# A change to a kernel

A Trainium2 kernel in raw Bass. Each change is traced through the code before it is run; then its result is given, and at the end why.

## The inputs

From the reference program:

~~~python
kernel_name = 'mk_cond_resid_d2_seqx_r2_2d6c65'
~~~

The reference program's inputs, by name, type and shape:

~~~text
x: float32 [16, 512, 512]
cond_1024: float32 [16, 512]
L0_cond_base_up: float32 [512, 512]
L0_cond_base_down: float32 [512, 512]
L0_cond_ln_gamma: float32 [512]
L0_cond_ln_beta: float32 [512]
L0_cond_W1: float32 [512, 512]
L0_cond_bias1: float32 [512]
L0_cond_W2: float32 [512, 16384]
L0_cond_bias2: float32 [16384]
L1_cond_Wx: float32 [512, 512]
L1_cond_Wh: float32 [512, 512]
L1_cond_b: float32 [512]
~~~

## The kernel

This version passes the check below. Parts that the changes do not touch are left out, as marked.

~~~python
from contextlib import ExitStack
import concourse.bass as bass
from concourse import mybir
P = 128
F32 = mybir.dt.float32
F32R = mybir.dt.float32r
F16 = mybir.dt.float16
U32 = mybir.dt.uint32
ALU = mybir.AluOpType
ACT = mybir.ActivationFunctionType
AX = mybir.AxisListType
RANK = 8
LN_EPS = 1e-5
PARTS = 2
H_SCALE = 2.0 ** 15
W_TOP = 2.0 ** 14
W_LEAST = 2.0 ** -26
GROUPS = 2
REPS = 2
HI, LO = 0, 1
PASSES = ((HI, HI), (HI, LO), (LO, HI))
BULK_BANKS = 6
IDLE_MM = 3
BANK_U = 0
BANK_MID = (1, 2, 3, 1)
BANK_V = 0
BANK_OUT = (2, 3, 1, 2)
BANK_XW = (4, 5, 1, 3)
BANK_ROW = 4
BANK_UP = (3, 2, 1, 3)
BANK_COND = 5
BANK_W1 = 4
BANK_SCALE = 0
COLG = 4
BANK_IDLE = 0
SQ = 32
WARM_MM = 12
def portions(costs, shares):
    total, out, i, at = sum(costs), [], 0, 0.0
    for n in range(len(shares)):
        first, end = i, total * sum(shares[:n + 1]) / sum(shares)
        while i < len(costs) and at + costs[i] / 2 <= end:
            at += costs[i]
            i += 1
        out.append((first, i if n < len(shares) - 1 else len(costs)))
    return out
def first_items(kt):
    items = [(m, k, p) for m in range(kt - 1) for k in range(kt) for p in range(len(PASSES))]
    items += [(m, g, -1 - w) for m in range(kt - 1) for g in range(GROUPS) for w in (HI, LO)]
    items += [(kt - 1, k, p) for k in range(kt) for p in range(len(PASSES))]
    return items + [(kt - 1, g, -1 - w) for g in range(GROUPS) for w in (HI, LO)]
def first_xw_items(kt):
    def part(pair, k):
        return [(m, k, p) for m in pair for p in range(len(PASSES))]
    early, late = (0, 1), (2, 3)
    items = [it for pair in (early, late) for k in range(kt - 1) for it in part(pair, k)]
    return items + part(early, kt - 1) + part(late, kt - 1)
def dense_items(kt, rank):
    main = [[(m, k, p) for k in range(kt) for p in range(len(PASSES))] for m in range(kt)]
    low = [[(m, g, -1 - w) for g in range(GROUPS) for w in (HI, LO)] for m in range(kt)]
    if rank:
        items = main[0] + main[1] + low[0] + main[2][:6] + low[1] + main[2][6:] + low[2] + main[3] + low[3]
        return items
    else:
        items = main[0][:9] + main[1][:9] + main[0][9:] + main[1][9:]
    for m in range(2, kt):
        items += main[m]
    return items
FIRST_SLOT = -21
XT_AT = (-21, -17, -8, -7)
XHI_AT = (-20, -16, -7, -6)
XLO_AT = (-6, -5, -4, -3)
X1LO_SLOT = (18, 20, 22, 23)
U_SLOT = (-2, -2, -2, -1)
V_SLOT = (10, 10, 10, 11)
MID_SLOTS = (-1, (0.6,) + (1,) * 10)
OUT_SLOTS = (11, (0.6,) + (1,) * 10)
XW_SLOTS = (22, (1,) * 8)
Y_SLOT = (3, 4, 7, 9)
STREAM = 40
UP3_AT, STATE_AT, SCALE_AT = 1, 1, 2
WH_HI_AT, WH_LO_AT = 2, 3
WX_HI_AT, WX_LO_AT = 28, 29
NEXT_ACT = {35: range(-21, -9), 39: range(-9, 0)}
NEXT_DVE = {35: range(-21, -9), 39: range(-9, 0)}
def build(nc: bass.Bass, x, cond, down, up, gamma, beta, w1, bias1, w2, bias2, wx, wh, b, y):
    B, T, D = x.shape
    KT = D // P
    TC = 512 // B
    NC = T // TC
    HT = KT // 2
    COLS = B * TC
    GB = B // GROUPS
    GC = GB * TC
    QUARTER = D * RANK
    W2C = P * RANK
    HALVES = 2 * 4 * KT
    HK = KT // 2
    WCOLS = W2C // COLG
    assert COLS == 512 and GB * RANK * REPS == P and NC % 2 == 0 and KT == 4 and TC == 32
    with ExitStack() as ctx:
        def sb(name, shape, dt=F32):
            return ctx.enter_context(nc.sbuf_tensor(name, shape, dt))
        def psum(name, shape, dt=F32):
            return ctx.enter_context(nc.psum_tensor(name, shape, dt))
        def sem(name):
            return ctx.enter_context(nc.semaphore(name))
        down_s = sb("down_s", [P, 2, KT, D], F32R)
        up_s = sb("up_s", [P, 2, KT, D], F32R)
        wx_s = sb("wx_s", [P, 2, KT, D], F32R)
        wh_s = sb("wh_s", [P, PARTS, KT, D], F16)
        a2_s = sb("a2_s", [P, KT, GROUPS, P], F32R)
        b1_s = sb("b1_s", [P, KT, GROUPS, P], F32R)
        b2_s = sb("b2_s", [P, 2, GROUPS, D], F32R)
        a1_s = sb("a1_s", [P, 2, GROUPS, D], F32R)
        RING = 4
# ... lines 117 to 120 left out
        x1 = [work[:, s, :].rearrange("p (k n) -> p k n", k=KT) for s in (5, 0, 1)]
        up_f, down_f, wx_f = [work[:, s, :].rearrange("p (k n) -> p k n", k=KT) for s in range(3)]
        wh_f = work[:, RING + 1, :].rearrange("p (k n) -> p k n", k=KT)
        act_x = sb("act_x", [P, 2, KT, COLS], F32R)
        act_s = sb("act_s", [P, 2, KT, COLS], F32R)
        mid_s = sb("mid_s", [P, 2, KT, COLS], F32R)
        gel = sb("gel", [P, 2, COLS])
        both = sb("both", [P // 2, COLS])
        rank = sb("rank", [P // 2, COLS])
        rank_s = sb("rank_s", [P, COLS], F32R)
        mask = sb("mask", [P // 2, COLS], U32)
        mask_b = sb("mask_b", [P, 2, GB])
        mask_i = sb("mask_i", [P, GB], U32)
        ident = sb("ident", [P, P])
        z = sb("z", [P, KT, B])
        hf = sb("hf", [P, 4, KT, B])
# ... lines 137 to 151 left out
        cn = gel[0:B]
# ... lines 153 to 158 left out
        fac = sb("fac", [P, 2, GROUPS, REPS, GB, RANK])
        rec = psum("rec", [P, 2, 512])
        R = [rec[:, f, 0:HT * (PARTS + 1) * B].rearrange("p (m j b) -> p m j b", m=HT, j=PARTS + 1) for f in range(2)]
        bulk = psum("bulk", [P, BULK_BANKS, 512])
# ... lines 163 to 196 left out
        fac_hi = sem("fac_hi")
# ... lines 198 to 200 left out
        fac_done = sem("fac_done")
        fac_tr = sem("fac_tr")
        fac_split = sem("fac_split")
        x_tr = sem("x_tr")
        u_mm = sem("u_mm")
        mid_mm = sem("mid_mm")
        v_mm = sem("v_mm")
# ... lines 208 to 210 left out
        y_done = sem("y_done")
        xhi_done = sem("xhi_done")
        xlo_done = sem("xlo_done")
        rank_low = sem("rank_low")
        rank_sum = sem("rank_sum")
        rank_sel = sem("rank_sel")
        rank_rnd = sem("rank_rnd")
        rank_done = sem("rank_done")
        gel_done = sem("gel_done")
        mid_done = sem("mid_done")
        x1_done = sem("x1_done")
        x1hi_done = sem("x1hi_done")
# ... lines 223 to 231 left out
        W2_TILES = [(q, dt) for q in (2, 3, 1, 0) for dt in range(KT)]
        LAST = len(W2_TILES) - 1
        UP_ENTRY, DOWN_ENTRY, W2_ENTRY = 0, 1, 2
        WX_ENTRY = HALVES + 2 - 4
        def arrived(eng, e):
            eng.wait_ge(ring_in[e % RING], 16 * (e // RING + 1))
        def w2_entry(i):
            e = W2_ENTRY + i
            return e if e < WX_ENTRY else e + 1
        def turned(n):
            return rec[:, n % 2, 512 - GROUPS * P:512]
        def turned_count(n):
            return (n % 8) - 3 if n < 8 else (n - 12) + 5
        def factor_views(n):
            q, dt = W2_TILES[n]
            if q in (1, 2):
                return (fac[:, n % 2, :, 0].rearrange("p g b r -> p g (b r)"),
                        (b1_s if q == 1 else a2_s)[:, dt].rearrange("p g (s n) -> p s g n", s=2))
            return (turned(n).rearrange("p (g n) -> p g n", g=GROUPS),
                    (a1_s if q == 0 else b2_s)[:, :, :, dt * P:(dt + 1) * P])
        def need(eng, s, n):
            if not isinstance(n, int) or n > 0:
                eng.wait_ge(s, n)
        def rows(a, c, k):
            return a[:, c * TC:(c + 1) * TC, k * P:(k + 1) * P].rearrange("b t (i q) -> i t b q", q=SQ)
        def move_y(eng, c, k, i):
            eng.dma_start(rows(y, c, k)[i], yn[i * SQ:(i + 1) * SQ, c % 2, :, k, :]).then_inc(y_out, 16)
        IN_OUT = 16 * KT * P // SQ
        block = ctx.enter_context(nc.Block())
        def stage_plan(items, by_slot):
            ends = {max(i for i, it in enumerate(items) if it[0] == m): m for m in range(KT)}
            starts = {min(i for i, it in enumerate(items) if it[0] == m): m for m in range(KT)}
            at = {m: next(r for r, part in by_slot.items() if i in part) for i, m in ends.items()}
            return items, by_slot, starts, ends, at
        def plan(rank, first, shares):
            items = dense_items(KT, rank)
            parts = portions([1 if p >= 0 else 0.5 for _, _, p in items], shares)
            return stage_plan(items, {first + n: range(*part) for n, part in enumerate(parts)})
        def cuts(first, at):
            return {first + n: range(a, e) for n, (a, e) in enumerate(zip((0,) + at, at))}
        def follow(s, x1lo):
            s["gel"] = [s["mid"][-1][m] for m in range(KT)]
            s["mlo"] = [r + 1 for r in s["gel"]]
            s["x1"] = [s["out"][-1][m] for m in range(KT)]
            s["x1hi"] = [r + 1 for r in s["x1"]]
            s["x1lo"] = x1lo
            s["xwev"] = [s["xw"][-1][m] for m in range(KT)]
            s["xt"], s["xhi"], s["xlo"] = XT_AT, XHI_AT, XLO_AT
            for e in "uv":
                s[e + "b"] = s[e][-1]
                s[e + "a"], s[e + "sel"], s[e + "lo"] = [s[e][-1] + j for j in (1, 2, 3)]
            return s
        STEADY = {"u": U_SLOT, "v": V_SLOT, "mid": plan(True, *MID_SLOTS), "out": plan(True, *OUT_SLOTS),
                  "xw": plan(False, *XW_SLOTS)}
        STEADY = follow(STEADY, X1LO_SLOT)
        def at_slots(items, slots, sizes):
            by_slot, a = {}, 0
            for r, size in zip(slots, sizes):
                by_slot[r] = range(by_slot[r].start if r in by_slot else a, a + size)
                a += size
            assert a == len(items)
            return stage_plan(items, by_slot)
        FIRST = {"u": (10,) * KT, "v": (25,) * KT,
                 "mid": at_slots(first_items(KT), (7, 8, 9, 11, 13, 14, 17, 19, 21), (6, 6, 6, 6, 6, 6, 12, 12, 4)),
                 "out": at_slots(first_items(KT), (23, 24, 26, 26, 27, 28, 30, 32, 33, 34, 36),
                                 (6, 6, 6, 6, 6, 6, 4, 4, 4, 12, 4)),
                 "xw": at_slots(first_xw_items(KT), (33, 35, 37, 37, 38, 38, 39, 39), (6,) * 8),
                 "xt": (5, 5, 6, 6), "xhi": (5, 6, 6, 7), "xlo": (6, 6, 7, 7),
                 "ub": 11, "ua": 12, "usel": 13, "ulo": 14, "gel": (17, 18, 19, 22), "mlo": (18, 19, 20, 22),
                 "vb": 25, "va": 26, "vsel": 27, "vlo": 28, "x1": (31, 33, 34, 37), "x1hi": (32, 33, 34, 37),
                 "x1lo": (32, 34, 35, 38), "xwev": (40,) * KT}
        def sched(n):
            return STEADY if n else FIRST
        def tile_at(at, t):
            return [m for m in range(KT) if at[m] == t]
        def run_chunks(dense_slot, chunk, ahead):
            for r in ahead:
                dense_slot(1, r)
            for c in range(NC):
                chunk(c)
        @block.sync
        def _(sp):
            sp.dma_start(cn[:, 0, :], cond).then_inc(cond_in, 16)
            sp.dma_start(w1_f, w1.rearrange("(k p) n -> p k n", p=P)).then_inc(w1_in, 16)
            def load(e):
# ... lines 317 to 335 left out
            def load_x(c, k):
                for i in range(P // SQ):
                    sp.dma_start(xn[i * SQ:(i + 1) * SQ, :, k, :], rows(x, c, k)[i]).then_inc(x_in[k], 16)
# ... lines 339 to 346 left out
            def next_x(c):
                for k in range(KT):
                    sp.wait_ge(x_tr, (c - 1) * KT + k + 1)
                    load_x(c, k)
            def store_y(c, quarters):
                for k in range(KT):
                    sp.wait_ge(y_done, c * KT + k + 1)
                    for i in quarters:
                        move_y(sp, c, k, i)
# ... lines 356 to 385 left out
        def _(act):
# ... lines 387 to 391 left out
            for q in range(4):
                act.dma_start(bias2T[:, q], bias2[q * QUARTER:(q + 1) * QUARTER].rearrange(
                    "(k p r) -> p k r", p=P, r=RANK)).then_inc(small_in, 16)
            arrived(act, DOWN_ENTRY)
            nc.scalar.copy(down_s[:, HI], down_f).then_inc(w_hi, 1)
            act.wait_ge(hT_mm, 1)
            act.wait_ge(vT_done, 1)
            for m in range(KT):
                for r in range(REPS):
                    last = nc.scalar.activation(h_rep[:, m, :, r, :], bulk[:, BANK_W1, m * B:(m + 1) * B].rearrange(
                        "p (g b) -> p g b", g=GROUPS), ACT.Gelu, bias=vT[:, 2, m:m + 1])
            last.then_inc(hT_done, 1)
            def up_high(k):
                act.wait_ge(up_tr, k + 1)
                nc.scalar.copy(up_s[:, HI, k], bulk[:, BANK_UP[k], :]).then_inc(up_hi, 1)
            for k in range(KT - 1):
                up_high(k)
            def factor_high(n):
                act.wait_ge(fac_done, n + 1)
                src, dst = factor_views(n)
                if W2_TILES[n][0] in (0, 3):
                    act.wait_ge(fac_tr, turned_count(n))
                nc.scalar.copy(dst[:, HI], src).then_inc(fac_hi, 1)
            def place(n, f):
                c, t = n // TC, n % TC
                if t == 0:
                    act.wait_ge(xw_done, (c + 1) * KT)
                nc.scalar.activation(R[f][:, :, PARTS, :],
                                     xw[:, c % 2].rearrange("p k (b t) -> p k b t", t=TC)[:, f * HT:(f + 1) * HT, :, t],
                                     ACT.Copy).then_inc(xw_placed, 1)
            def dense_slot(n, r):
                at = sched(n)
                for k in tile_at(at["xhi"], r):
                    act.wait_ge(x_tr, n * KT + k + 1)
                    if k == 0:
                        need(act, mid_mm, n * KT)
                    nc.scalar.copy(act_x[:, HI, k], x1[n % 3][:, k]).then_inc(xhi_done, 1)
                for e, slot, mm, bank in ((0, at["ub"], u_mm, BANK_U), (1, at["vb"], v_mm, BANK_V)):
                    if r == slot:
                        act.wait_ge(mm, n + 1)
                        need(act, rank_sel, 2 * n + e)
                        nc.scalar.copy(both[:], bulk[P // 2:P, bank, :]).then_inc(rank_low, 1)
                for m in tile_at(at["gel"], r):
                    act.wait_ge(mid_mm, n * KT + m + 1)
                    need(act, mid_done, n * KT + m - 1)
                    if m == 0:
                        need(act, out_mm, n * KT)
                    nc.scalar.activation(gel[:, m % 2], bulk[:, BANK_MID[m], :], ACT.Gelu)
                    nc.scalar.activation(mid_s[:, HI, m], bulk[:, BANK_MID[m], :], ACT.Gelu).then_inc(gel_done, 1)
                for m in tile_at(at["x1hi"], r):
                    act.wait_ge(x1_done, n * KT + m + 1)
                    if m == 0:
                        need(act, xw_mm, n * KT)
                    nc.scalar.copy(act_s[:, HI, m], x1[n % 3][:, m]).then_inc(x1hi_done, 1)
                for m in tile_at(at["xwev"], r):
                    act.wait_ge(xw_mm, n * KT + m + 1)
                    if m == 0:
                        need(act, y_out, IN_OUT * (n - 1))
                    nc.scalar.activation(xw[:, n % 2, m], bulk[:, BANK_XW[m], :], ACT.Identity,
                                         bias=bs[:, m:m + 1], scale=fwd).then_inc(xw_done, 1)
            for i in range(STREAM + 1):
                for n in range(LAST + 1):
                    if i == 2 * n + 3:
                        factor_high(n)
                if i == UP3_AT:
                    up_high(KT - 1)
                if i == WH_HI_AT:
                    act.wait_ge(scl_done, 1)
                    nc.scalar.activation(wh_s[:, 0], wh_f, ACT.Identity, scale=w_scale).then_inc(wh_hi, 1)
                if i == WX_HI_AT:
                    arrived(act, WX_ENTRY)
                    nc.scalar.copy(wx_s[:, HI], wx_f).then_inc(w_hi, 1)
                dense_slot(0, i)
                for r in NEXT_ACT.get(i, ()):
# ... lines 466 to 482 left out
            for k in range(KT):
                act.wait_ge(y_done, (NC - 1) * KT + k + 1)
                for i in (2, 3):
                    move_y(act, NC - 1, k, i)
        @block.vector
        def _(dve):
            links = {chain: 0, ln_chain: 0}
            def link(ins, s=chain):
                links[s] += 1
                ins.then_inc(s, 1)
                dve.wait_ge(s, links[s])
            nc.vector.memset(ones[:], 1.0)
            nc.vector.memset(sc1[:], 0.0)
            link(nc.vector.memset(exp_bits[:], float("inf")))
            nc.vector.memset(rank[:], 0.0)
            dve.wait_ge(cond_in, 16)
            link(nc.vector.tensor_reduce(ln[:, 0:1], cn[:, 0, :], AX.X, ALU.add), ln_chain)
            link(nc.vector.tensor_scalar(ln[:, 1:2], ln[:, 0:1], 1.0 / D, None, ALU.mult), ln_chain)
            link(nc.vector.tensor_scalar(cn[:, 1, :], cn[:, 0, :], ln[:, 1:2], None, ALU.subtract), ln_chain)
            link(nc.vector.tensor_tensor_reduce(out=both[0:B, :], in0=cn[:, 1, :], in1=cn[:, 1, :], scale=1.0,
                                                scalar=0.0, op0=ALU.mult, op1=ALU.add, accum_out=ln[:, 2:3]), ln_chain)
            link(nc.vector.tensor_scalar(ln[:, 3:4], ln[:, 2:3], 1.0 / D, LN_EPS, ALU.mult, ALU.add), ln_chain)
            dve.wait_ge(h0_tr, 1)
# ... lines 506 to 513 left out
            dve.wait_ge(vec_tr, 1)
            nc.vector.tensor_copy(vT[:], bulk[:, BANK_COND, 256:256 + 4 * KT].rearrange("p (v k) -> p v k", v=4)).then_inc(vT_done, 1)
            dve.wait_ge(cond_tr, 1)
            dve.wait_ge(vT_done, 1)
# ... lines 518 to 521 left out
            def split_weight(n, src, dst):
                dve.wait_ge(w_hi, n + 1)
                nc.vector.tensor_tensor(dst[:, LO], src, dst[:, HI].bitcast(F32), ALU.subtract).then_inc(w_split, 1)
# ... lines 525 to 531 left out
            def split_up(k):
                src = bulk[:, BANK_UP[k], :]
                dve.wait_ge(up_hi, k + 1)
                nc.vector.tensor_tensor(up_s[:, LO, k], src, up_s[:, HI, k].bitcast(F32),
                                        ALU.subtract).then_inc(up_split, 1)
            for k in range(KT - 1):
                split_up(k)
# ... lines 539 to 544 left out
            link(nc.vector.reciprocal(sc1[:, 1:2], sc1[:, 2:3]))
            nc.vector.tensor_scalar(sc1[:, 0:1], sc1[:, 1:2], 1 / H_SCALE, None, ALU.mult).then_inc(sc1_done, 1)
            dve.wait_ge(pool_set, 7)
            link(nc.vector.tensor_tensor(mask_i[:], mask_b[:, 0, :], mask_b[:, 1, :], ALU.add))
            mv = mask[:].rearrange("p (g b t) -> p g b t", g=GROUPS, t=TC)
            for g in range(GROUPS):
                nc.vector.tensor_copy(mv[:, g], mask_i[0:P // 2, :].rearrange("p (b o) -> p b o", o=1)
                                      .broadcast_to([P // 2, GB, TC]))
            dve.wait_ge(scl_mm, 1)
            link(nc.vector.tensor_copy(scl[:], bulk[:, BANK_SCALE, 0:3]))
            nc.vector.tensor_scalar(bs[:], vT[:, 3, :], fwd, None, ALU.mult).then_inc(scl_done, 1)
# ... lines 556 to 558 left out
            def row_turn(n):
                dve.wait_ge(row_mm, 2 * n + 2)
                need(dve, fac_done, n - 1)
                nc.vector.transpose(wturn[:, n % 2].rearrange("p (r c) -> p r c", r=RANK),
                                    bulk[:, BANK_ROW + n % 2, 0:WCOLS].rearrange(
                                        "p (d r) -> p r d", r=RANK)).then_inc(row_done, 1)
            def factor(n):
                q, dt = W2_TILES[n]
                f = fac[:, n % 2]
                dve.wait_ge(row_done, n + 1)
                if n == 0:
                    dve.wait_ge(small_in, 64)
                if n >= 2:
                    dve.wait_ge(fac_split, n - 1)
                sums = wturn[:, n % 2]
                bias = bias2T[:, q, dt:dt + 1, :]
                if q in (1, 2):
                    out = f[:, :, 0]
                    sums = sums.rearrange("p (r g e b) -> p g e b r", r=RANK, g=GROUPS, e=REPS)[:, :, 0]
                    bias = bias.rearrange("p (o a) r -> p o a r", o=1).broadcast_to([P, GROUPS, GB, RANK])
                else:
                    out = f.rearrange("p g e b r -> p (g e b) r")
                    sums = sums.rearrange("p (r c) -> p c r", r=RANK)
                    bias = bias.broadcast_to([P, REPS * B, RANK])
                nc.vector.tensor_tensor(out, sums, bias, ALU.add).then_inc(fac_done, 1)
            def split_factor(n):
                src, dst = factor_views(n)
                dve.wait_ge(fac_hi, n + 1)
                nc.vector.tensor_tensor(dst[:, LO], src, dst[:, HI].bitcast(F32), ALU.subtract).then_inc(fac_split, 1)
            def turn_x(n, k):
                if n == 0:
                    dve.wait_ge(wh_split, 1)
                dve.wait_ge(x_in[k], IN_OUT // KT * (n + 1))
                nc.vector.transpose(x1[n % 3][:, k].rearrange("p (b t) -> p b t", t=TC), xn[:, :, k, :]).then_inc(x_tr, 1)
            def dense_slot(n, r):
                at = sched(n)
                for k in tile_at(at["xt"], r):
                    turn_x(n, k)
                for k in tile_at(at["xlo"], r):
                    dve.wait_ge(xhi_done, n * KT + k + 1)
                    nc.vector.tensor_tensor(act_x[:, LO, k], x1[n % 3][:, k], act_x[:, HI, k].bitcast(F32),
                                            ALU.subtract).then_inc(xlo_done, 1)
                for e, name, bank in ((0, "u", BANK_U), (1, "v", BANK_V)):
                    if r == at[name + "a"]:
                        dve.wait_ge(rank_low, 2 * n + e + 1)
                        nc.vector.tensor_tensor(both[:], both[:], bulk[0:P // 2, bank, :], ALU.add).then_inc(rank_sum, 1)
                    if r == at[name + "sel"]:
                        dve.wait_ge(rank_sum, 2 * n + e + 1)
                        nc.vector.copy_predicated(rank[:], mask[:], both[:]).then_inc(rank_sel, 1)
                        dve.wait_ge(rank_sel, 2 * n + e + 1)
                        if e == 0:
                            need(dve, out_mm, n * KT)
                        else:
                            dve.wait_ge(mid_mm, (n + 1) * KT)
                        nc.vector.tensor_copy(rank_s[0:P // 2, :], rank[:]).then_inc(rank_rnd, 1)
                    if r == at[name + "lo"]:
                        dve.wait_ge(rank_rnd, 2 * n + e + 1)
                        nc.vector.tensor_tensor(rank_s[P // 2:P, :], rank[:], rank_s[0:P // 2, :].bitcast(F32),
                                                ALU.subtract).then_inc(rank_done, 1)
                for m in tile_at(at["mlo"], r):
                    dve.wait_ge(gel_done, n * KT + m + 1)
                    nc.vector.tensor_tensor(mid_s[:, LO, m], gel[:, m % 2], mid_s[:, HI, m].bitcast(F32),
                                            ALU.subtract).then_inc(mid_done, 1)
                for m in tile_at(at["x1"], r):
                    dve.wait_ge(out_mm, n * KT + m + 1)
                    nc.vector.scalar_tensor_tensor(out=x1[n % 3][:, m], in0=x1[n % 3][:, m], scalar=2.0,
                                                   in1=bulk[:, BANK_OUT[m], :], op0=ALU.mult,
                                                   op1=ALU.add).then_inc(x1_done, 1)
                for m in tile_at(at["x1lo"], r):
                    dve.wait_ge(x1hi_done, n * KT + m + 1)
                    nc.vector.tensor_tensor(act_s[:, LO, m], x1[n % 3][:, m], act_s[:, HI, m].bitcast(F32),
                                            ALU.subtract).then_inc(x1lo_done, 1)
            def turn_y(c, k):
                if k == 0:
                    dve.wait_ge(sum_done, TC * (c + 1))
                    dve.wait_ge(xw_placed, 2 * (TC * (c + 1) - 1))
                nc.vector.transpose(yn[:, c % 2, :, k, :], x1[c % 3][:, k].rearrange(
                    "p (b t) -> p b t", t=TC)).then_inc(y_done, 1)
            for i in range(STREAM + 1):
                for n in range(LAST + 1):
                    if i == 2 * n + 2:
                        row_turn(n)
                    if i == 2 * n + 3:
                        factor(n)
                for n in range(LAST + 1):
                    if i == 2 * n + (3 if W2_TILES[n][0] in (1, 2) else 4):
                        split_factor(n)
                if i == WH_LO_AT:
                    dve.wait_ge(wh_hi, 1)
                    nc.vector.scalar_tensor_tensor(out=wh_s[:, 1], in0=wh_f, scalar=w_scale, in1=wh_s[:, 0],
                                                   op0=ALU.mult, op1=ALU.subtract).then_inc(wh_split, 1)
                if i == WX_LO_AT:
                    split_weight(1, wx_f, wx_s)
# ... lines 652 to 686 left out
        def _(pe):
# ... lines 688 to 699 left out
            def first_state(m):
                for k in range(KT):
                    last = nc.tensor.matmul(Z0[:, m, :], wh_f[:, k, m * P:(m + 1) * P], h0T[:, k, :],
                                            start=(k == 0), stop=(k == KT - 1))
                return last
# ... lines 705 to 712 left out
            for m in range(KT):
                for k in range(KT):
                    last = nc.tensor.matmul(bulk[:, BANK_W1, m * B:(m + 1) * B], w1_f[:, k, m * P:(m + 1) * P], cT[:, k, :],
                                            start=(k == 0), stop=(k == KT - 1))
            last.then_inc(hT_mm, 1)
            def turn_up(k):
                for n in range(KT):
                    last = nc.tensor.transpose(bulk[:, BANK_UP[k], n * P:(n + 1) * P],
                                               up_f[:, n, k * P:(k + 1) * P], ident[:])
                last.then_inc(up_tr, 1)
            arrived(pe, UP_ENTRY)
            for k in range(KT - 1):
                turn_up(k)
            def turn(n):
                pe.wait_ge(fac_done, n + 1)
                pe.wait_ge(fac_split, n - 1)
                if n == KT:
                    pe.wait_ge(up_split, KT)
                if n == KT + 1:
                    pe.wait_ge(z0_done, 1)
                for g in range(GROUPS):
                    last = nc.tensor.transpose(turned(n)[:, g * P:(g + 1) * P],
                                               fac[:, n % 2, g].rearrange("p e b r -> p (e b r)"), ident[:])
                last.then_inc(fac_tr, 1)
            def row(i):
                n, half = i // 2, i % 2
# ... lines 739 to 744 left out
                for k in range(HK):
                    for j in range(COLG):
                        last = nc.tensor.matmul(bulk[j * SQ:(j + 1) * SQ, BANK_ROW + n % 2, 0:WCOLS],
                                                h_rep[:, half * HK + k].rearrange("p g e b -> p (g e b)"), raw[:, k, j, :],
                                                start=(half == k == 0), stop=(half == 1 and k == HK - 1),
                                                skip_group_check=True)
                last.then_inc(row_mm, 1)
            def rank_in(out_bank, fac_s, src, k):
                for g in range(GROUPS):
                    for a in (HI, LO):
                        last = nc.tensor.matmul(bulk[:, out_bank, g * GC:(g + 1) * GC], fac_s[:, k, g, :],
                                                src[:, a, k, g * GC:(g + 1) * GC], start=(k == g == a == 0),
                                                stop=(k == KT - 1 and a == LO), skip_group_check=True)
                return last
            def dense(stage_plan, i, banks, w_s, src, rank_f, done):
                items, _, starts, ends, _ = stage_plan
                m, k, p = items[i]
                if p >= 0:
                    a, w = PASSES[p]
                    mm = nc.tensor.matmul(bulk[:, banks[m], :], w_s[:, w, k, m * P:(m + 1) * P], src[:, a, k, :],
                                          start=(i in starts), stop=(i in ends), skip_group_check=True)
                else:
                    mm = nc.tensor.matmul(bulk[:, banks[m], k * GC:(k + 1) * GC],
                                          rank_f[:, -1 - p, k, m * P:(m + 1) * P], rank_s[:, k * GC:(k + 1) * GC],
                                          start=False, stop=(i in ends), skip_group_check=True)
                if i in ends:
                    mm.then_inc(done, 1)
            def quadrant(fo, fi):
                for m in range(HT):
                    for k in range(fi * HT, (fi + 1) * HT):
                        n = fo * HT + m
                        for q in range(PARTS):
                            last = nc.tensor.matmul(R[fo][:, m, 0:PARTS, :], wh_s[:, q, k, n * P:(n + 1) * P],
                                                    hs[:, k, :, :], start=(m == k == q == 0),
                                                    stop=(k == KT - 1 and q == PARTS - 1), skip_group_check=True)
                return last
            def dense_slot(n, r):
                mid, out, xw_plan = sched(n)["mid"], sched(n)["out"], sched(n)["xw"]
                for k in tile_at(sched(n)["u"], r):
                    pe.wait_ge(xlo_done, n * KT + k + 1)
                    if n == 0:
                        pe.wait_ge(fac_split, k + 1)
                    last = rank_in(BANK_U, a2_s, act_x, k)
                    if k == KT - 1:
                        last.then_inc(u_mm, 1)
                for i in mid[1].get(r, ()):
                    m, k, p = mid[0][i]
                    if i == 0 and n == 0:
                        pe.wait_ge(w_split, 1)
                        pe.wait_ge(up_split, KT)
                    if i in mid[2] and m in (0, 2):
                        need(pe, xw_done, (n - 1) * KT + 3 + m // 2)
                    if i in mid[2] and m == KT - 1:
                        pe.wait_ge(gel_done, n * KT + 1)
                    if n == 0 and m == 0 and p == 0:
                        pe.wait_ge(xlo_done, k + 1)
                    if p == -1 and m == k == 0:
                        pe.wait_ge(rank_done, 2 * n + 1)
                    if n == 0 and p == -1 and k == 0:
                        pe.wait_ge(fac_split, KT + m + 1)
                    dense(mid, i, BANK_MID, down_s, act_x, b2_s, mid_mm)
                for k in tile_at(sched(n)["v"], r):
                    pe.wait_ge(mid_done, n * KT + k + 1)
                    if n == 0:
                        pe.wait_ge(fac_split, 2 * KT + k + 1)
                    last = rank_in(BANK_V, b1_s, mid_s, k)
                    if k == KT - 1:
                        last.then_inc(v_mm, 1)
                for i in out[1].get(r, ()):
                    m, k, p = out[0][i]
                    if i == 0:
                        pe.wait_ge(mid_done, n * KT + KT)
                    if i in out[2] and m == KT - 1:
                        pe.wait_ge(x1_done, n * KT + 1)
                    if p == -1 and m == k == 0:
                        pe.wait_ge(rank_done, 2 * n + 2)
                    if n == 0 and p == -1 and k == 0:
                        pe.wait_ge(fac_split, 3 * KT + m + 1)
                    dense(out, i, BANK_OUT, up_s, mid_s, a1_s, out_mm)
                for i in xw_plan[1].get(r, ()):
                    m, k, p = xw_plan[0][i]
                    if i == 0 and n == 0:
                        pe.wait_ge(w_split, 2)
                    if i in xw_plan[2] and m < 2:
                        need(pe, xw_done, (n - 1) * KT + m + 1)
                    if n == 0 and i in xw_plan[2] and m == 2:
                        pe.wait_ge(x1_done, m + 1)
                    if p == 0 and m == 0:
                        pe.wait_ge(x1lo_done, n * KT + k + 1)
                    dense(xw_plan, i, BANK_XW, wx_s, act_s, None, xw_mm)
# ... lines 835 to 875 left out
_INS = ["x", "cond_1024", "L0_cond_base_down", "L0_cond_base_up", "L0_cond_ln_gamma", "L0_cond_ln_beta", "L0_cond_W1",
        "L0_cond_bias1", "L0_cond_W2", "L0_cond_bias2", "L1_cond_Wx", "L1_cond_Wh", "L1_cond_b"]
def kernel(**inputs):
# ... lines 879 to 884 left out
    for name in _INS:
        a = _np.ascontiguousarray(inputs[name])
        arrays[f"in_{name}_dram"] = a
        args.append(nc.dram_tensor(f"in_{name}_dram", a.shape, _mybir.dt.from_np(a.dtype), kind="ExternalInput").ap())
    out = nc.dram_tensor("out_0_dram", inputs["x"].shape, _mybir.dt.float32, kind="ExternalOutput").ap()
# ... lines 890 to 893 left out
~~~

## The check

Each version is built for the chip and then run in the instruction-level simulator with its race detector on. The run must end, and the outputs must be finite and agree with the reference within bounds. A version can fail by a data race, a semaphore race, a deadlock, NaN or inf, wrong values, a read of memory that it has not written, or a refusal by the build. The simulator fills memory that was never written with NaN and refuses most reads of bytes that still belong to an earlier tile.

## Change 1, to the kernel above

~~~diff
--- before.py
+++ after.py
@@ -71,11 +71,11 @@
 XHI_AT = (-20, -16, -7, -6)
 XLO_AT = (-6, -5, -4, -3)
 X1LO_SLOT = (18, 20, 22, 23)
-U_SLOT = (-2, -2, -2, -1)
-V_SLOT = (10, 10, 10, 11)
-MID_SLOTS = (-1, (0.6,) + (1,) * 10)
-OUT_SLOTS = (11, (0.6,) + (1,) * 10)
-XW_SLOTS = (22, (1,) * 8)
+U_SLOT = -2
+V_SLOT = 10
+MID_SLOTS = (-1, (1,) * 11)
+OUT_SLOTS = (11, (1,) * 10 + (0.5,))
+XW_SLOTS = (21, (0.5,) + (1,) * 8)
 Y_SLOT = (3, 4, 7, 9)
 STREAM = 40
 UP3_AT, STATE_AT, SCALE_AT = 1, 1, 2
@@ -92,6 +92,8 @@
     COLS = B * TC
     GB = B // GROUPS
     GC = GB * TC
+    JB = B // COLG
+    JC = JB * TC
     QUARTER = D * RANK
     W2C = P * RANK
     HALVES = 2 * 4 * KT
@@ -109,8 +111,8 @@
         up_s = sb("up_s", [P, 2, KT, D], F32R)
         wx_s = sb("wx_s", [P, 2, KT, D], F32R)
         wh_s = sb("wh_s", [P, PARTS, KT, D], F16)
-        a2_s = sb("a2_s", [P, KT, GROUPS, P], F32R)
-        b1_s = sb("b1_s", [P, KT, GROUPS, P], F32R)
+        a2_f = sb("a2_f", [P, KT, B * RANK])
+        b1_f = sb("b1_f", [P, KT, B * RANK])
         b2_s = sb("b2_s", [P, 2, GROUPS, D], F32R)
         a1_s = sb("a1_s", [P, 2, GROUPS, D], F32R)
         RING = 4
@@ -124,13 +126,12 @@
         act_x = sb("act_x", [P, 2, KT, COLS], F32R)
         act_s = sb("act_s", [P, 2, KT, COLS], F32R)
         mid_s = sb("mid_s", [P, 2, KT, COLS], F32R)
-        gel = sb("gel", [P, 2, COLS])
-        both = sb("both", [P // 2, COLS])
-        rank = sb("rank", [P // 2, COLS])
+        gel = sb("gel", [P, KT, COLS])
+        rank = sb("rank", [P, JC])
         rank_s = sb("rank_s", [P, COLS], F32R)
-        mask = sb("mask", [P // 2, COLS], U32)
+        mask = sb("mask", [P, JC], U32)
         mask_b = sb("mask_b", [P, 2, GB])
-        mask_i = sb("mask_i", [P, GB], U32)
+        mask_i = sb("mask_i", [P, JB], U32)
         ident = sb("ident", [P, P])
         z = sb("z", [P, KT, B])
         hf = sb("hf", [P, 4, KT, B])
@@ -211,11 +212,10 @@
         y_done = sem("y_done")
         xhi_done = sem("xhi_done")
         xlo_done = sem("xlo_done")
-        rank_low = sem("rank_low")
-        rank_sum = sem("rank_sum")
         rank_sel = sem("rank_sel")
         rank_rnd = sem("rank_rnd")
         rank_done = sem("rank_done")
+        gel_f = sem("gel_f")
         gel_done = sem("gel_done")
         mid_done = sem("mid_done")
         x1_done = sem("x1_done")
@@ -243,12 +243,8 @@
         def turned_count(n):
             return (n % 8) - 3 if n < 8 else (n - 12) + 5
         def factor_views(n):
-            q, dt = W2_TILES[n]
-            if q in (1, 2):
-                return (fac[:, n % 2, :, 0].rearrange("p g b r -> p g (b r)"),
-                        (b1_s if q == 1 else a2_s)[:, dt].rearrange("p g (s n) -> p s g n", s=2))
             return (turned(n).rearrange("p (g n) -> p g n", g=GROUPS),
-                    (a1_s if q == 0 else b2_s)[:, :, :, dt * P:(dt + 1) * P])
+                    (a1_s if W2_TILES[n][0] == 0 else b2_s)[:, :, :, W2_TILES[n][1] * P:(W2_TILES[n][1] + 1) * P])
         def need(eng, s, n):
             if not isinstance(n, int) or n > 0:
                 eng.wait_ge(s, n)
@@ -278,8 +274,7 @@
             s["xwev"] = [s["xw"][-1][m] for m in range(KT)]
             s["xt"], s["xhi"], s["xlo"] = XT_AT, XHI_AT, XLO_AT
             for e in "uv":
-                s[e + "b"] = s[e][-1]
-                s[e + "a"], s[e + "sel"], s[e + "lo"] = [s[e][-1] + j for j in (1, 2, 3)]
+                s[e + "sel"], s[e + "lo"] = s[e] + 1, s[e] + 2
             return s
         STEADY = {"u": U_SLOT, "v": V_SLOT, "mid": plan(True, *MID_SLOTS), "out": plan(True, *OUT_SLOTS),
                   "xw": plan(False, *XW_SLOTS)}
@@ -291,14 +286,14 @@
                 a += size
             assert a == len(items)
             return stage_plan(items, by_slot)
-        FIRST = {"u": (10,) * KT, "v": (25,) * KT,
+        FIRST = {"u": 10, "v": 25,
                  "mid": at_slots(first_items(KT), (7, 8, 9, 11, 13, 14, 17, 19, 21), (6, 6, 6, 6, 6, 6, 12, 12, 4)),
                  "out": at_slots(first_items(KT), (23, 24, 26, 26, 27, 28, 30, 32, 33, 34, 36),
                                  (6, 6, 6, 6, 6, 6, 4, 4, 4, 12, 4)),
                  "xw": at_slots(first_xw_items(KT), (33, 35, 37, 37, 38, 38, 39, 39), (6,) * 8),
                  "xt": (5, 5, 6, 6), "xhi": (5, 6, 6, 7), "xlo": (6, 6, 7, 7),
-                 "ub": 11, "ua": 12, "usel": 13, "ulo": 14, "gel": (17, 18, 19, 22), "mlo": (18, 19, 20, 22),
-                 "vb": 25, "va": 26, "vsel": 27, "vlo": 28, "x1": (31, 33, 34, 37), "x1hi": (32, 33, 34, 37),
+                 "usel": 12, "ulo": 13, "gel": (17, 18, 19, 22), "mlo": (18, 19, 20, 22),
+                 "vsel": 26, "vlo": 27, "x1": (31, 33, 34, 37), "x1hi": (32, 33, 34, 37),
                  "x1lo": (32, 34, 35, 38), "xwev": (40,) * KT}
         def sched(n):
             return STEADY if n else FIRST
@@ -407,10 +402,8 @@
             for k in range(KT - 1):
                 up_high(k)
             def factor_high(n):
-                act.wait_ge(fac_done, n + 1)
+                act.wait_ge(fac_tr, turned_count(n))
                 src, dst = factor_views(n)
-                if W2_TILES[n][0] in (0, 3):
-                    act.wait_ge(fac_tr, turned_count(n))
                 nc.scalar.copy(dst[:, HI], src).then_inc(fac_hi, 1)
             def place(n, f):
                 c, t = n // TC, n % TC
@@ -426,17 +419,11 @@
                     if k == 0:
                         need(act, mid_mm, n * KT)
                     nc.scalar.copy(act_x[:, HI, k], x1[n % 3][:, k]).then_inc(xhi_done, 1)
-                for e, slot, mm, bank in ((0, at["ub"], u_mm, BANK_U), (1, at["vb"], v_mm, BANK_V)):
-                    if r == slot:
-                        act.wait_ge(mm, n + 1)
-                        need(act, rank_sel, 2 * n + e)
-                        nc.scalar.copy(both[:], bulk[P // 2:P, bank, :]).then_inc(rank_low, 1)
                 for m in tile_at(at["gel"], r):
                     act.wait_ge(mid_mm, n * KT + m + 1)
-                    need(act, mid_done, n * KT + m - 1)
                     if m == 0:
                         need(act, out_mm, n * KT)
-                    nc.scalar.activation(gel[:, m % 2], bulk[:, BANK_MID[m], :], ACT.Gelu)
+                    nc.scalar.activation(gel[:, m], bulk[:, BANK_MID[m], :], ACT.Gelu).then_inc(gel_f, 1)
                     nc.scalar.activation(mid_s[:, HI, m], bulk[:, BANK_MID[m], :], ACT.Gelu).then_inc(gel_done, 1)
                 for m in tile_at(at["x1hi"], r):
                     act.wait_ge(x1_done, n * KT + m + 1)
@@ -451,7 +438,7 @@
                                          bias=bs[:, m:m + 1], scale=fwd).then_inc(xw_done, 1)
             for i in range(STREAM + 1):
                 for n in range(LAST + 1):
-                    if i == 2 * n + 3:
+                    if i == 2 * n + 3 and W2_TILES[n][0] in (0, 3):
                         factor_high(n)
                 if i == UP3_AT:
                     up_high(KT - 1)
@@ -495,11 +482,12 @@
             nc.vector.memset(sc1[:], 0.0)
             link(nc.vector.memset(exp_bits[:], float("inf")))
             nc.vector.memset(rank[:], 0.0)
+            nc.vector.memset(gel[:, KT - 1], 0.0)
             dve.wait_ge(cond_in, 16)
             link(nc.vector.tensor_reduce(ln[:, 0:1], cn[:, 0, :], AX.X, ALU.add), ln_chain)
             link(nc.vector.tensor_scalar(ln[:, 1:2], ln[:, 0:1], 1.0 / D, None, ALU.mult), ln_chain)
             link(nc.vector.tensor_scalar(cn[:, 1, :], cn[:, 0, :], ln[:, 1:2], None, ALU.subtract), ln_chain)
-            link(nc.vector.tensor_tensor_reduce(out=both[0:B, :], in0=cn[:, 1, :], in1=cn[:, 1, :], scale=1.0,
+            link(nc.vector.tensor_tensor_reduce(out=gel[0:B, 2, :], in0=cn[:, 1, :], in1=cn[:, 1, :], scale=1.0,
                                                 scalar=0.0, op0=ALU.mult, op1=ALU.add, accum_out=ln[:, 2:3]), ln_chain)
             link(nc.vector.tensor_scalar(ln[:, 3:4], ln[:, 2:3], 1.0 / D, LN_EPS, ALU.mult, ALU.add), ln_chain)
             dve.wait_ge(h0_tr, 1)
@@ -545,11 +533,11 @@
             link(nc.vector.reciprocal(sc1[:, 1:2], sc1[:, 2:3]))
             nc.vector.tensor_scalar(sc1[:, 0:1], sc1[:, 1:2], 1 / H_SCALE, None, ALU.mult).then_inc(sc1_done, 1)
             dve.wait_ge(pool_set, 7)
-            link(nc.vector.tensor_tensor(mask_i[:], mask_b[:, 0, :], mask_b[:, 1, :], ALU.add))
-            mv = mask[:].rearrange("p (g b t) -> p g b t", g=GROUPS, t=TC)
-            for g in range(GROUPS):
-                nc.vector.tensor_copy(mv[:, g], mask_i[0:P // 2, :].rearrange("p (b o) -> p b o", o=1)
-                                      .broadcast_to([P // 2, GB, TC]))
+            link(nc.vector.tensor_tensor(mask_b[:, 0, :], mask_b[:, 0, :], mask_b[:, 1, :], ALU.add))
+            link(nc.vector.tensor_tensor(mask_i[:], mask_b[:, 0, 0:JB], mask_b[:, 0, JB:GB], ALU.add))
+            nc.vector.tensor_copy(mask[:].rearrange("p (b t) -> p b t", t=TC),
+                                  mask_i[:].rearrange("p (b o) -> p b o", o=1).broadcast_to([P, JB, TC]))
+            nc.vector.tensor_copy(rank_s[:], gel[:, KT - 1])
             dve.wait_ge(scl_mm, 1)
             link(nc.vector.tensor_copy(scl[:], bulk[:, BANK_SCALE, 0:3]))
             nc.vector.tensor_scalar(bs[:], vT[:, 3, :], fwd, None, ALU.mult).then_inc(scl_done, 1)
@@ -564,26 +552,24 @@
                                         "p (d r) -> p r d", r=RANK)).then_inc(row_done, 1)
             def factor(n):
                 q, dt = W2_TILES[n]
-                f = fac[:, n % 2]
                 dve.wait_ge(row_done, n + 1)
                 if n == 0:
                     dve.wait_ge(small_in, 64)
-                if n >= 2:
-                    dve.wait_ge(fac_split, n - 1)
                 sums = wturn[:, n % 2]
                 bias = bias2T[:, q, dt:dt + 1, :]
                 if q in (1, 2):
-                    out = f[:, :, 0]
+                    out = (b1_f if q == 1 else a2_f)[:, dt].rearrange("p (g b r) -> p g b r", g=GROUPS, r=RANK)
                     sums = sums.rearrange("p (r g e b) -> p g e b r", r=RANK, g=GROUPS, e=REPS)[:, :, 0]
                     bias = bias.rearrange("p (o a) r -> p o a r", o=1).broadcast_to([P, GROUPS, GB, RANK])
                 else:
-                    out = f.rearrange("p g e b r -> p (g e b) r")
+                    need(dve, fac_tr, turned_count(n) - 2)
+                    out = fac[:, n % 2].rearrange("p g e b r -> p (g e b) r")
                     sums = sums.rearrange("p (r c) -> p c r", r=RANK)
                     bias = bias.broadcast_to([P, REPS * B, RANK])
                 nc.vector.tensor_tensor(out, sums, bias, ALU.add).then_inc(fac_done, 1)
             def split_factor(n):
                 src, dst = factor_views(n)
-                dve.wait_ge(fac_hi, n + 1)
+                dve.wait_ge(fac_hi, turned_count(n))
                 nc.vector.tensor_tensor(dst[:, LO], src, dst[:, HI].bitcast(F32), ALU.subtract).then_inc(fac_split, 1)
             def turn_x(n, k):
                 if n == 0:
@@ -598,26 +584,31 @@
                     dve.wait_ge(xhi_done, n * KT + k + 1)
                     nc.vector.tensor_tensor(act_x[:, LO, k], x1[n % 3][:, k], act_x[:, HI, k].bitcast(F32),
                                             ALU.subtract).then_inc(xlo_done, 1)
-                for e, name, bank in ((0, "u", BANK_U), (1, "v", BANK_V)):
-                    if r == at[name + "a"]:
-                        dve.wait_ge(rank_low, 2 * n + e + 1)
-                        nc.vector.tensor_tensor(both[:], both[:], bulk[0:P // 2, bank, :], ALU.add).then_inc(rank_sum, 1)
+                for e, name, mm, bank in ((0, "u", u_mm, BANK_U), (1, "v", v_mm, BANK_V)):
                     if r == at[name + "sel"]:
-                        dve.wait_ge(rank_sum, 2 * n + e + 1)
-                        nc.vector.copy_predicated(rank[:], mask[:], both[:]).then_inc(rank_sel, 1)
+                        dve.wait_ge(mm, n + 1)
+                        need(dve, rank_done, 2 * n + e)
+                        nc.vector.copy_predicated(rank[:], mask[:], bulk[:, bank, 0:JC]).then_inc(rank_sel, 1)
                         dve.wait_ge(rank_sel, 2 * n + e + 1)
                         if e == 0:
                             need(dve, out_mm, n * KT)
                         else:
                             dve.wait_ge(mid_mm, (n + 1) * KT)
-                        nc.vector.tensor_copy(rank_s[0:P // 2, :], rank[:]).then_inc(rank_rnd, 1)
+                        for j in range(COLG):
+                            last = nc.vector.tensor_copy(rank_s[j * SQ:(j + 1) * SQ, j * JC:(j + 1) * JC],
+                                                         rank[j * SQ:(j + 1) * SQ, :])
+                        last.then_inc(rank_rnd, 1)
                     if r == at[name + "lo"]:
                         dve.wait_ge(rank_rnd, 2 * n + e + 1)
-                        nc.vector.tensor_tensor(rank_s[P // 2:P, :], rank[:], rank_s[0:P // 2, :].bitcast(F32),
-                                                ALU.subtract).then_inc(rank_done, 1)
+                        for j in range(COLG):
+                            low = (j * SQ + P // 2) % P
+                            last = nc.vector.tensor_tensor(
+                                rank_s[low:low + SQ, j * JC:(j + 1) * JC], rank[j * SQ:(j + 1) * SQ, :],
+                                rank_s[j * SQ:(j + 1) * SQ, j * JC:(j + 1) * JC].bitcast(F32), ALU.subtract)
+                        last.then_inc(rank_done, 1)
                 for m in tile_at(at["mlo"], r):
                     dve.wait_ge(gel_done, n * KT + m + 1)
-                    nc.vector.tensor_tensor(mid_s[:, LO, m], gel[:, m % 2], mid_s[:, HI, m].bitcast(F32),
+                    nc.vector.tensor_tensor(mid_s[:, LO, m], gel[:, m], mid_s[:, HI, m].bitcast(F32),
                                             ALU.subtract).then_inc(mid_done, 1)
                 for m in tile_at(at["x1"], r):
                     dve.wait_ge(out_mm, n * KT + m + 1)
@@ -641,7 +632,7 @@
                     if i == 2 * n + 3:
                         factor(n)
                 for n in range(LAST + 1):
-                    if i == 2 * n + (3 if W2_TILES[n][0] in (1, 2) else 4):
+                    if i == 2 * n + 4 and W2_TILES[n][0] in (0, 3):
                         split_factor(n)
                 if i == WH_LO_AT:
                     dve.wait_ge(wh_hi, 1)
@@ -725,7 +716,7 @@
                 turn_up(k)
             def turn(n):
                 pe.wait_ge(fac_done, n + 1)
-                pe.wait_ge(fac_split, n - 1)
+                need(pe, fac_split, turned_count(n) - 2)
                 if n == KT:
                     pe.wait_ge(up_split, KT)
                 if n == KT + 1:
@@ -749,12 +740,12 @@
                                                 start=(half == k == 0), stop=(half == 1 and k == HK - 1),
                                                 skip_group_check=True)
                 last.then_inc(row_mm, 1)
-            def rank_in(out_bank, fac_s, src, k):
-                for g in range(GROUPS):
-                    for a in (HI, LO):
-                        last = nc.tensor.matmul(bulk[:, out_bank, g * GC:(g + 1) * GC], fac_s[:, k, g, :],
-                                                src[:, a, k, g * GC:(g + 1) * GC], start=(k == g == a == 0),
-                                                stop=(k == KT - 1 and a == LO), skip_group_check=True)
+            def rank_in(out_bank, factor, src):
+                for k in range(KT):
+                    for j in range(COLG):
+                        last = nc.tensor.matmul(bulk[j * SQ:(j + 1) * SQ, out_bank, 0:JC],
+                                                factor[:, k, j * SQ:(j + 1) * SQ], src[:, k, j * JC:(j + 1) * JC],
+                                                start=(k == 0), stop=(k == KT - 1), skip_group_check=True)
                 return last
             def dense(stage_plan, i, banks, w_s, src, rank_f, done):
                 items, _, starts, ends, _ = stage_plan
@@ -780,13 +771,11 @@
                 return last
             def dense_slot(n, r):
                 mid, out, xw_plan = sched(n)["mid"], sched(n)["out"], sched(n)["xw"]
-                for k in tile_at(sched(n)["u"], r):
-                    pe.wait_ge(xlo_done, n * KT + k + 1)
+                if r == sched(n)["u"]:
+                    pe.wait_ge(x_tr, (n + 1) * KT)
                     if n == 0:
-                        pe.wait_ge(fac_split, k + 1)
-                    last = rank_in(BANK_U, a2_s, act_x, k)
-                    if k == KT - 1:
-                        last.then_inc(u_mm, 1)
+                        pe.wait_ge(fac_done, KT)
+                    rank_in(BANK_U, a2_f, x1[n % 3]).then_inc(u_mm, 1)
                 for i in mid[1].get(r, ()):
                     m, k, p = mid[0][i]
                     if i == 0 and n == 0:
@@ -801,15 +790,13 @@
                     if p == -1 and m == k == 0:
                         pe.wait_ge(rank_done, 2 * n + 1)
                     if n == 0 and p == -1 and k == 0:
-                        pe.wait_ge(fac_split, KT + m + 1)
+                        pe.wait_ge(fac_split, m + 1)
                     dense(mid, i, BANK_MID, down_s, act_x, b2_s, mid_mm)
-                for k in tile_at(sched(n)["v"], r):
-                    pe.wait_ge(mid_done, n * KT + k + 1)
+                if r == sched(n)["v"]:
+                    pe.wait_ge(gel_f, (n + 1) * KT)
                     if n == 0:
-                        pe.wait_ge(fac_split, 2 * KT + k + 1)
-                    last = rank_in(BANK_V, b1_s, mid_s, k)
-                    if k == KT - 1:
-                        last.then_inc(v_mm, 1)
+                        pe.wait_ge(fac_done, 3 * KT)
+                    rank_in(BANK_V, b1_f, gel).then_inc(v_mm, 1)
                 for i in out[1].get(r, ()):
                     m, k, p = out[0][i]
                     if i == 0:
@@ -819,7 +806,7 @@
                     if p == -1 and m == k == 0:
                         pe.wait_ge(rank_done, 2 * n + 2)
                     if n == 0 and p == -1 and k == 0:
-                        pe.wait_ge(fac_split, 3 * KT + m + 1)
+                        pe.wait_ge(fac_split, KT + m + 1)
                     dense(out, i, BANK_OUT, up_s, mid_s, a1_s, out_mm)
                 for i in xw_plan[1].get(r, ()):
                     m, k, p = xw_plan[0][i]
~~~

### Trace

1. The hunks, in order.
   - Constants: `U_SLOT`, `V_SLOT` become scalars, and the mid, out and xw shares change (xw starts at 21).
   - `JB`, `JC` are new. `a2_s`, `b1_s` (split F32R) become `a2_f`, `b1_f` (F32).
   - `gel` goes from 2 to KT slots, `both` goes, and `rank`, `mask`, `mask_i` change shape.
   - Semaphores: `rank_low`, `rank_sum` go, `gel_f` comes.
   - `factor_views`, `follow`, `FIRST`: only q 0 and 3 are split, and the sel/lo slots move.
   - ACT: `factor_high` waits change, the copy of `both` goes, gel loses its `mid_done` wait and gains `gel_f`.
   - DVE: zero of `gel[:, 3]`, scratch in `gel[0:B, 2]`, new mask build, `rank_s` zeroed, factor waits, sel/lo per quadrant.
   - PE: `turn` wait, `rank_in` as column tiles in bank 0, u waits `x_tr`, v waits `gel_f`, new `fac_split` counts.

2. Shapes. TC=32 gives B=16, GB=8, JB=4, JC=128. `a2_f[:, k, j*32:+32]` holds batches 4j..4j+3 times 8 ranks, and `src[:, k, j*128:+128]` holds the columns of the same batches. The output is quadrant j, columns 0:128 of bank 0. Does `start=(k == 0)` once per j clear another j's sum? The Trainium skill's PSUM page gives the zero region as bank × the quadrants written, so each j clears only its own.

3. Space per partition: the factors lose 4096 bytes, `gel` gains 4096, `both` loses 2048, `rank` and `mask` lose 1536 each. The total falls.

4. The `rank_s` layout. For j=2 the batches are 8..11, group 1, locals 0..3. The rows of `b2_s` are (e b r) with e duplicated, so rows 0-31 and 64-95 carry the same factors. HI goes to rows 64-95 and LO to `(64+64)%128 = 0`. For j=1, HI is at 32-63 and LO at 96-127. The remaining rows of each column block must be zero: `tensor_copy(rank_s[:], gel[:, KT - 1])` supplies that from the memset. A linked instruction follows both the memset and that copy, so later DVE work waits past them. ACT overwrites `gel[:, 3]` only after `mid_mm`, whose matmuls waited for `rank_done`.

5. The mask: the first sum folds p//8 modulo 8 and the second modulo 4, if `mask_b` is the batch mask that the old `mask_i` implied; its writer is left out. Row p of quadrant j then selects batch (p//8)%4. The in-place first add is linked before the second reads it.

6. Operands of the sel/lo code. `copy_predicated` takes one PSUM input, starting at partition 0. The lo subtraction has both SBUF inputs at quadrant j, and only its output differs, so it is no instruction of the hanging kind.

7. Factor counts. `turned_count` is 1..4 for n=4..7 and 5..8 for n=12..15. ACT raises `fac_hi` eight times and DVE raises `fac_split` eight times. `turn(6)` needs 1, which is the split of 4. `turn(12)` needs 3, the split of 6, the last user of `turned(0)`. `factor(12)` needs `fac_tr` 3, the turn of 6. The mid low terms wait 1..4 and the out low terms 5..8. `fac_done` 4 and 12 come at i=9 and i=25, before or beside u at 10 and v at 25. These counts agree.

8. Does ACT overwrite `gel[:, m]` under v or under the mlo reads, now that its `mid_done` wait is gone? At m=0 it does `need(act, out_mm, n * KT)`. The previous out followed v on PE and itself waited `mid_done` at n·KT. Both readers are covered, and gel m=1..3 follow m=0 on ACT.

9. Bank 0. v follows PE's own wait on `rank_done` 2n+1. The next u (slot -2, which is slot 30 of the previous chunk) follows the wait on 2n+2. The idle matmuls' lines are left out.

10. Plans. The out total is 56 over 10.5 shares, 5.33 each. x1 falls at slots 15, 17, 18, 21, x1hi one slot later, and x1lo at 18, 20, 22, 23. xw takes three items in slot 21 (k=0, needs x1lo 1), reaches k=2 in slot 22 (x1lo 3, DVE slot 22), and k=3 in slot 24. DVE slot 22 needs ACT slot 19, so no cycle appears. For mid, 5.09 per slot puts the first low item in slot 3, against ulo at 0.

11. Waits removed with u. The old text was `pe.wait_ge(xlo_done, n * KT + k + 1)` for each k, before `rank_in` read `act_x`. The new text is `pe.wait_ge(x_tr, (n + 1) * KT)`. For x1 this suffices. But mid, one slot later, still reads `act_x`. Its own wait is `if n == 0 and m == 0 and p == 0: pe.wait_ge(xlo_done, k + 1)`, for chunk 0 only. Who orders mid of n ≥ 1 after the split?

12. The HI half at n=1. Mid item 0 does `need(pe, xw_done, (n - 1) * KT + 3 + m // 2)`, that is 3. ACT reaches those evictions at i=40, after the xhi copies of `NEXT_ACT[39]`. ACT is a strict FIFO, so the third eviction stands behind all four copies. HI is ordered.

13. The LO half at n=1. Item 2 has p=2, `PASSES[2] = (LO, HI)`, and reads `act_x[:, LO, 0]` in slot -1, the first mid slot. DVE writes it at slot -6, in `NEXT_DVE[39]`. PE's earlier waits on DVE:
    - `x_tr` 8 is raised by `turn_x(1, 3)` at slot -7, before any of the four subtractions at -6..-3;
    - `x1lo_done` 4 of chunk 0 comes from i=38;
    - `rank_done` 3 is awaited only at the first low item, after 24 main items.

    ACT's `xw_done` brings nothing: its printed waits there are `x_tr` and `xw_mm`, neither raised by the subtractions. So no printed edge leads from `xlo_done` to item 2.

14. Could the recurrence supply the edge? In a middle chunk, PE probably waits on state produced after slot -3 of DVE, but those lines are left out. For chunk 1, `run_chunks` issues the `ahead` slots before `chunk(0)`; if slot -1 is among them, no recurrence step stands between. The exact PE range and its `chunk` are partly left out, as is ACT's tail.

15. Weighing. Arithmetic, layout, space and counts hold. The fault that the printed lines show is the lost `xlo_done` order: PE reads the low half of `act_x` in chunk 1 while the DVE subtraction writing it is unordered, however early it tends to finish. A race detector should report this before any numeric difference. A pass would need an ordering edge in the unprinted lines. The forecast is a data race on `act_x`.

Verdict before the run: it fails with a data race (chance of passing: 20 in 100).

### Result

The version failed with a data race.

~~~text
RaceCondition: Single-core race (core 0)
READ(act_x) without proper synchronization with prior op WRITE(act_x) which is DVE instruction #128, but this READ is only synchronized with DVE instructions through #127.
Prior Instruction I-6378 : DVE TensorTensor wait:S[xhi_done]>=5 out=[dt.float32r@act_x_set+2048:[[4096, 128], [1, 512]]] in=[dt.float32@work_set:[[12288, 128], [1, 512]], dt.float32@act_x_set:[[4096, 128], [1, 512]]] op=AluOpType.subtract  update:S[xlo_done]++1
Current Instruction I-14307 :  PE Matmult out=[dt.float32@bulk_set+512:[[3072, 128], [1, 512]]] in=[dt.float32r@act_x_set+2048:[[4096, 128], [1, 512]], dt.float32r@down_s_set:[[4096, 128], [1, 128]]] start_tensor_calc=False stop_tensor_calc=False tile_size=(128, 128) tile_position=(0, 0) 
~~~

## Trying a fix

Steps 11 and 13 found it: offset 2048 of `act_x` is the low half at k = 0, `xhi_done` >= 5 marks chunk 1, and `bulk` + 512 is `BANK_MID[0]`. Mid must wait for `xlo_done` in every chunk. No other printed reader lost its cover.

~~~diff
--- before.py
+++ after.py
@@ -786,6 +786,6 @@
                     if i in mid[2] and m == KT - 1:
                         pe.wait_ge(gel_done, n * KT + 1)
-                    if n == 0 and m == 0 and p == 0:
-                        pe.wait_ge(xlo_done, k + 1)
+                    if m == 0 and p == 0:
+                        pe.wait_ge(xlo_done, n * KT + k + 1)
                     if p == -1 and m == k == 0:
                         pe.wait_ge(rank_done, 2 * n + 1)
~~~

Each k of m = 0 now waits for its own subtraction, and later m follow on PE. The counts n * 4 + k + 1 match the increments, and chunk 0 is unchanged. DVE issues the subtractions by slot -3 and mid starts at slot -1, so a deadlock is unlikely; the old u waited for the same counts one slot earlier. The remaining risk is a second race that this one hid, likely around bank 0 in unprinted idle matmuls. Chance of passing: 85 in 100.

The patched version passed the check.

The pass confirms that the missing PE wait was the fault, and the patch cures it; it was not run on a chip. The wait stands at p = 0, while the low half is first read at p = 2, so it comes two matmuls earlier than the fault requires. Counted from mid's start in slot -1, the forecast's "one slot earlier" holds for k = 0..2 alone: `U_SLOT = (-2, -2, -2, -1)` put k = 3 in slot -1, ahead of mid's items. The feared bank 0 race, a guess at unprinted lines, did not appear.

## Why change 1 failed

The deciding rule is from the Trainium skill's architecture page: engines run in parallel and synchronize only through semaphores. Before the change, in every chunk after the first, u's four waits stood ahead of mid in PE's queue, k=0..2 in slot -2 and k=3 in slot -1, and so ordered mid's reads too. In chunk 0 mid starts at slot 7, before u at slot 10, and needed the waits of its own that it has. On a chip the unordered read could multiply the previous chunk's low half.

The trace in hindsight. The forecast of a data race was right. Steps 11 and 13 decided it. The recount agrees: 56/10.5 = 5.33, x1 at 15, 17, 18, 21, three xw items in slot 21, `turned_count` 1..4 and 5..8. Step 14 rested on left-out lines and a guess about the recurrence: for chunk 1 the message settles that no edge covered the read, while later chunks were not tested without the wait. Step 5's mask writer and step 9's idle matmuls were also left out; the patched version keeps both, so its pass supports them in the simulator.

To carry over. When a stage is moved to another operand and its waits go with it, list the later readers on the same engine that relied on those waits, and check chunks after the first where the remaining wait is guarded by `n == 0`.
